# A change to a kernel

A Trainium2 kernel in raw Bass. Each change is traced through the code before it is run; then its result is given, and at the end why.

## The inputs

From the reference program:

~~~python
kernel_name = 'mk_hybrid_d1_jaxref_r8_7645d6'
~~~

The reference program's inputs, by name, type and shape:

~~~text
L0_attn_a_x: float32 [8, 256, 128]
L0_attn_a_Wq: float32 [128, 128]
L0_attn_a_Wk: float32 [128, 128]
L0_attn_a_Wv: float32 [128, 128]
L0_attn_a_Wo: float32 [128, 128]
L0_attn_b_qkv_w: float32 [384, 128]
L0_attn_b_qkv_b: float32 [384]
L0_attn_b_proj_w: float32 [128, 128]
L0_attn_b_proj_b: float32 [128]
L0_ffn_router_w: float32 [64, 128]
L0_ffn_e_bias: float32 [64]
L0_ffn_Wg: float32 [64, 128, 64]
L0_ffn_Wu: float32 [64, 128, 64]
L0_ffn_Wd: float32 [64, 64, 128]
L0_ffn_SWg: float32 [128, 128]
L0_ffn_SWu: float32 [128, 128]
L0_ffn_SWd: float32 [128, 128]
~~~

## The kernel

This version passes the check below. Parts that the changes do not touch are left out, as marked.

~~~python
from contextlib import ExitStack
import concourse.bass as bass
from concourse import mybir
F32 = mybir.dt.float32
F32R = mybir.dt.float32r
ALU = mybir.AluOpType
ACT = mybir.ActivationFunctionType
AX_X = mybir.AxisListType.X
P = 128
B, N = 8, 256
T = B * N
TILES = T // P
H, HD = 16, 8
E, I = 64, 64
# ... lines 15 to 19 left out
UNITS = H // 2
# ... lines 21 to 43 left out
        self.eng, self.sem, self.n = eng, sem, 0
# ... lines 45 to 49 left out
def hybrid(nc, x, consts, wA, wB, bqk, brow, rwT, wexp, out):
    ctx = ExitStack()
    def sem(name):
        return ctx.enter_context(nc.semaphore(name))
    c_d = nc.dram_tensor("routing_coefficients", [E, T], F32, kind="Internal").ap()
    o_d = nc.dram_tensor("heads_by_row", [CHUNKS - 1, 4, VH, T], F32, kind="Internal").ap()
    with ctx:
# ... lines 57 to 222 left out
        s_xnT = sem("xnT_in_psum")
        s_xT = sem("xT_ready")
        s_qk = sem("qk_in_psum")
        s_v = sem("v_in_psum")
        s_vc = sem("v_copied")
        s_sq = sem("squares_ready")
        s_hi = sem("qk_highs_ready")
        s_lo = sem("qk_lows_ready")
        s_nrm = sem("norms_in_psum")
        s_rd = sem("norms_copied")
        s_tab = sem("norm_tables_ready")
        s_tT = sem("tables_transposed")
        s_tq = sem("q_table_ready")
        s_tk = sem("k_table_ready")
        s_selL = sem("selected_left_in_psum")
        s_selR = sem("selected_right_in_psum")
        s_outL = sem("selected_left_copied")
        s_outR = sem("selected_right_copied")
        s_D = sem("diff_in_psum")
        s_N = sem("diff_clamped")
        s_G = sem("reciprocal_in_psum")
        s_X = sem("ratio_ready")
        s_P = sem("ratio_product_ready")
        s_R = sem("roots_ready")
        s_S = sem("root_sum_ready")
        s_W = sem("weights_ready")
        s_pv = sem("pv_in_psum")
        s_ev = sem("pv_copied")
        s_oP = sem("o_token_major_in_psum")
        s_on = sem("o_normalised")
        s_oT = sem("oT_in_psum")
        s_oTs = sem("oT_ready")
        s_wo = sem("projection_in_psum")
        s_ores = sem("attention_added")
        s_pbx = sem("projection_bias_added")
        s_whi = sem("expert_weight_highs_ready")
        s_perm = sem("permutations_ready")
        s_sgn = sem("rotation_signs_ready")
        s_nat = sem("rope_tables_in_psum")
        s_natc = sem("rope_tables_ready")
        s_p1 = sem("q_rope_parts_in_psum")
        s_p2 = sem("k_rope_parts_in_psum")
        s_u = sem("rope_products_ready")
        s_rope = sem("rope_ready")
        s_s1 = sem("b_scores_in_psum")
        s_mx = sem("b_max_read")
        s_ms = sem("b_max_split_ready")
        s_mT = sem("b_maxT_in_psum")
        s_mr = sem("b_maxT_ready")
        s_mq = sem("b_max_rows_in_psum")
        s_q2 = sem("b_shifted_q_ready")
        s_s2 = sem("b_shifted_in_psum")
        s_e = sem("b_weights_ready")
        s_bpv = sem("b_pv_in_psum")
        s_bev = sem("b_pv_copied")
        s_ost = sem("b_heads_stored")
        s_old = sem("b_rows_loaded")
        s_fstat = sem("f_stats_ready")
        s_fstd = sem("f_std_ready")
# ... lines 282 to 287 stand in the diff
        s_xl = sem("x_low_ready")
        s_ch = sem("coefT_ready")
        s_lg = sem("logits_in_psum")
        s_sc = sem("scores_ready")
        s_cf = sem("coef_ready")
        s_cT = sem("coefT_in_psum")
        s_cst = [sem(f"coef_stored{g}") for g in range(2)]
        s_wl = [sem(f"expert_weights_loaded{s}") for s in range(2)]
        s_ws = sem("expert_weights_split")
        s_z = sem("zero_ready")
        s_g = sem("gate_in_psum")
        s_u_ = sem("up_in_psum")
        s_cl = [[sem(f"expert_coefs{side}_loaded{s}") for s in range(4)] for side in range(2)]
        s_sg = sem("silu_ready")
        s_h1 = sem("gate_up_ready")
        s_h = sem("h_ready")
        s_hh = sem("h_hi_ready")
        s_hl = sem("h_lo_ready")
        s_yd = sem("down_done")
        s_yT = sem("yT_ready")
        s_yP = sem("y_token_major_in_psum")
        s_res = sem("residual_added")
        s_dve = sem("dve_steps")
        s_act = sem("act_steps")
        s_pool = sem("pool_steps")
        block = ctx.enter_context(nc.Block())
        def meet(eng, n):
            eng.sem_inc(s_phase, 1)
            eng.wait_ge(s_phase, 5 * n)
        def lap(f, i, g):
            return GROUPS * f + 2 * i + g + 1
        def group(i, g, width=GT):
            return bass.ds(i * (2 * width) + g * width, width)
        def tok(s, m=0, n=N):
            return slice(s * N + m, s * N + m + n)
        def side(g):
            return 3 * (g % 2)
        def unit_b(U):
            G = U // UNITS
            return 4 * (G % 2) + U % UNITS // 2, G // 2, 2 * (U % 2)
        def gtok(g):
            return slice(g * GT, (g + 1) * GT)
        @block.sync
        def _(sp):
            x_tiles = x.rearrange("b (m p) d -> p (b m) d", p=P)
            def load_x(g):
                tiles = slice(g * GTILES, (g + 1) * GTILES)
                sp.dma_start(X[:, tiles, :], x_tiles[:, tiles, :]).then_inc(s_x[g], 16)
            load_x(0)
            sp.dma_start(cst[:, :], consts[:, C_ID:C_ID + P]).then_inc(s_id, 16)
            sp.dma_start(wa[:, :], wA).then_inc(s_wa, 16)
            for g in range(1, GROUPS):
                load_x(g)
            sp.dma_start(wo_b[:, :], wB[:, 3 * P:4 * P]).then_inc(s_in, 16)
            sp.dma_start(pb_s[:, :], brow[0:1, P:2 * P].broadcast_to([P, P])).then_inc(s_in, 16)
            sp.dma_start(eb_s[:, :], brow[0:1, 2 * P:2 * P + E].broadcast_to([P, E])).then_inc(s_in, 16)
            sp.dma_start(rw_s[:, :], rwT).then_inc(s_in, 16)
            def load_coefs(row0, s, side):
                for e in range(2):
# ... lines 347 to 362 left out
            def store_coefs(f, i):
                for g in range(2):
                    sp.wait_ge(s_ch, lap(f, i, g) + CR_GRP)
# ... lines 366 to 404 left out
            for c in range(CHUNKS - 1):
# ... lines 406 to 409 left out
                if c >= 1:
                    sp.wait_ge(s_on, B + c)
# ... lines 412 to 414 left out
            sp.wait_ge(s_q2, 2 * B)
# ... lines 416 to 430 left out
        def _(pe):
# ... lines 432 to 443 left out
            def project_a(g):
                if g == 0:
                    pe.wait_ge(s_wn, 2)
                elif g >= 2:
# ... lines 448 to 458 left out
            def norms_a(g):
# ... lines 460 to 462 left out
                elif g >= 2:
# ... lines 464 to 586 left out
            def o_transposed(s):
                pe.wait_ge(s_on, s + 1)
# ... lines 589 to 596 left out
            def samples_a():
                diff(0)
                recip(0)
                for s in range(B):
                    for u in range(UNITS):
# ... lines 602 to 608 left out
                        if 2 <= s:
                            if u == 3:
                                o_token_major(s - 2)
                            elif u == 5:
                                o_transposed(s - 2)
                            elif u == 7:
# ... lines 615 to 634 left out
            def rope_tables():
                pe.wait_ge(s_perm, 1)
                pe.wait_ge(s_xh, lap(0, 1, 0))
# ... lines 638 to 651 left out
                    pe.wait_ge(s_vc, GROUPS + g)
                pe.wait_ge(s_xT, GROUPS + g + 1)
                mm(bank(1), w2[:, 0, 0, :], b_xT[g % 2][:, :])
                mm(bank(2), w2[:, 0, 1, :], b_xT[g % 2][:, :]).then_inc(s_p1, 1)
                if g >= 1:
                    pe.wait_ge(s_u, 2 * g)
                mm(bank(3), w2[:, 1, 0, :], b_xT[g % 2][:, :])
                mm(bank(0), w2[:, 1, 1, :], b_xT[g % 2][:, :]).then_inc(s_p2, 1)
            def values_b(g):
                pe.wait_ge(s_u, 2 * g + 1)
                for t in range(GTILES):
                    last = mm(bank(1)[:, t * P:(t + 1) * P], b_xT[g % 2][:, t * P:(t + 1) * P], wv_b[:, :])
                last.then_inc(s_v, 1)
            def select_q_b(g):
                pe.wait_ge(s_hi, GROUPS + g + 1)
                pe.wait_ge(s_lo, GROUPS + g + 1)
                q_steps = ((sel[:, S_QH], b_qh[g % 2]), (sel[:, S_QL], b_ql[g % 2]))
                pe.wait_ge(s_outL, 4 * GROUPS + 2 * g)
                select_half(0, q_steps)
                pe.wait_ge(s_outR, 3 * GROUPS + 2 * g)
                select_half(1, q_steps)
            def select_k_b(g):
                k_steps = ((sel[:, S_KH], b_kh[g % 2]), (sel[:, S_KL], b_kl[g % 2]))
                pe.wait_ge(s_outL, 4 * GROUPS + 2 * g + 1)
                select_half(0, k_steps)
                pe.wait_ge(s_outR, 3 * GROUPS + 2 * g + 1)
                select_half(1, k_steps)
            def prepare_b():
                keep_busy(0, 14)
                xn_transposed_b(0)
                project_b(0)
                values_b(0)
                xn_transposed_b(1)
                for g in range(GROUPS):
                    if g + 1 < GROUPS:
                        project_b(g + 1)
                    else:
                        pe.wait_ge(s_u, 2 * GROUPS)
                        pe.wait_ge(s_vc, 2 * GROUPS)
                        b_tiles(-1, 0)
                        keep_busy(2, 8)
                    select_q_b(g)
                    if g + 1 < GROUPS:
                        values_b(g + 1)
                    else:
                        keep_busy(2, 3)
                        b_tiles(-1, 1)
                    if g + 2 < GROUPS:
                        xn_transposed_b(g + 2)
                    select_k_b(g)
            def keep_busy(n, k):
                for _ in range(k):
                    mm(bank(n), sel[:, S_QH].rearrange("p c r -> p (c r)"), sel[:, :].rearrange("p s c r -> p (s c r)"))
            def b_score_step(U, nt, i):
                s, c, j0 = unit_b(U)
                return mm(bank(i)[:, nt * N:(nt + 1) * N], b_qt[rows(j0 + i), c, tok(s, nt * P, P)],
                          b_kt[rows(j0 + i), c, tok(s)], tile_position=(32 * (j0 + i), 0))
            def b_shifted_step(U, mt, i):
# ... lines 710 to 715 stand in the diff
                    pe.wait_ge(s_outL, 4 * GROUPS + 2)
                    pe.wait_ge(s_outR, 3 * GROUPS + 2)
                elif V == 4:
                    pe.wait_ge(s_outL, 4 * GROUPS + 4)
                    pe.wait_ge(s_outR, 3 * GROUPS + 4)
                elif V == UNITS:
                    pe.wait_ge(s_outL, 6 * GROUPS)
                    pe.wait_ge(s_outR, 5 * GROUPS)
                if shifted and U % (UNITS // 2) == 0:
                    pe.wait_ge(s_q2, U // (UNITS // 2) + 1)
                if shifted and U >= 2:
# ... lines 727 to 732 stand in the diff
                    for half in range(MT):
                        if scores:
                            last = b_score_step(V, half, i)
                            if half == MT - 1:
                                last.then_inc(s_s1, 1)
                        if shifted:
                            last = b_shifted_step(U, half, i)
                            if half == MT - 1 and i == 1:
                                last.then_inc(s_s2, 1)
            def b_max_transposed(s):
                pe.wait_ge(s_ms, s + 1)
                if s == 0:
                    pe.wait_ge(s_outR, 5 * GROUPS)
                else:
                    pe.wait_ge(s_q2, 2 * s)
                if s in (4, 6):
                    pe.wait_ge(s_oTs, B + s // 2 - 1)
                elif s in (5, 7):
                    pe.wait_ge(s_ores, B + s // 2 - 1)
                for nt in range(MT):
                    last = pe.transpose(bank(7)[:, nt * P:(nt + 1) * P], mtok[:, nt, :].bitcast(F32), ident)
                last.then_inc(s_mT, 1)
            def b_max_selected(s, half):
                if half == 0:
                    pe.wait_ge(s_mr, s + 1)
                else:
                    pe.wait_ge(s_q2, 2 * s + 1)
                for c in range(2):
                    last = mm(bank(7)[:, c * N:(c + 1) * N], mxs[:, 2 * half + c, :], mxT[:, :])
                last.then_inc(s_mq, 1)
            def b_max_step(V):
                s, at = (V - UNITS) // UNITS, (V - UNITS) % UNITS
                if V >= UNITS and at == 0:
                    b_max_transposed(s)
                elif V >= UNITS and at in (1, 2):
                    b_max_selected(s, at - 1)
            def pv_b(C, half):
                s, c, _ = unit_b(2 * C)
                pe.wait_ge(s_e, 2 * (C + 1))
                if C % 2 == 0 and half == 0 and C >= 2:
                    pe.wait_ge(s_bev, C // 2)
                last = pv(vt, s, c, wr[:, C % CHUNKS, :], bank(6)[:, C % 2 * N:(C % 2 + 1) * N], (half,))
                if half == MT - 1:
                    last.then_inc(s_bpv, 1)
            def samples_b():
                for V in range(2, AHEAD):
                    b_tiles(-1, V)
                    b_max_step(V)
                    if V >= AHEAD - 3:
                        keep_busy(2, 6)
                for U in range(B * UNITS + 3):
                    V = U + AHEAD
                    b_tiles(U, V)
                    if U >= 3:
                        pv_b((U - 3) // 2, (U - 3) % 2)
                    if V < (B + 1) * UNITS:
                        b_max_step(V)
                    if V < B * UNITS:
                        b_path_step(V)
                    else:
                        b_tail_step(U)
            def token_major(half, n):
                for r in range(8):
                    last = pe.transpose(bank(n + r // 4)[:, r % 4 * P:(r % 4 + 1) * P],
                                        o_all[:, 3, :].rearrange("p (l r) -> p r l", r=16)[:, 8 * half + r, :], ident)
                last.then_inc(s_oP, 1)
            def transposed(c, n):
                for j in range(4):
                    last = pe.transpose(bank(n)[:, j * P:(j + 1) * P], b_otok[c % 2][:, j, :], ident)
                last.then_inc(s_oT, 1)
            def projected(c, n):
                pe.wait_ge(s_oTs, B + c + 1)
                for j in range(4):
                    last = mm(bank(n)[:, j * P:(j + 1) * P], b_oT[c % 2][:, j * P:(j + 1) * P], wo_b[:, :])
                last.then_inc(s_wo, 1)
            def b_path_step(V):
                if V in (38, 54):
                    c = (V - 38) // 16
                    pe.wait_ge(s_q2, 2 * (V // UNITS))
                    pe.wait_ge(s_on, B + c + 1)
                    transposed(c, 7)
                elif V in (43, 59):
                    pe.wait_ge(s_q2, 2 * (V // UNITS))
                    projected((V - 43) // 16, 7)
            def b_tail_step(U):
                if U == 53:
                    pe.wait_ge(s_mx, 2 * B * UNITS - 1)
                    f_transposed(1, 0, 0)
                elif U == 55:
                    pe.wait_ge(s_mx, 2 * B * UNITS)
                    f_transposed(1, 0, 1)
                elif U == 56:
# ... lines 825 to 840 stand in the diff
                projected(3, 3)
                f_transposed(1, 1, 0)
                pe.wait_ge(s_ores, B + 3)
                logits(1, 1, 0)
                keep_busy(4, 4)
                f_transposed(1, 1, 1)
                keep_busy(4, 3)
                logits(1, 1, 1)
            def normal_bank(f, i, g):
                return spare(f, i, g) if f == 0 else (0, 1, 7, 6)[2 * i + g]
            def logit_bank(f, i, g):
                at = bank(spare(f, i, g) + 1) if f == 0 else bank(i)[:, g * GTILES * E:(g + 1) * GTILES * E]
                return at[:, 0:GTILES * E]
# ... lines 854 to 860 stand in the diff
                last.then_inc(s_fxnT, 1)
            def logits(f, i, g):
                pe.wait_ge(s_fxT, lap(f, i, g))
                for j in range(GTILES):
                    last = mm(logit_bank(f, i, g)[:, j * E:(j + 1) * E], f_xT[2 * i + g][:, j * P:(j + 1) * P],
                              rw_s[:, :])
                last.then_inc(s_lg, 1)
            def coefs_transposed(f, i):
                pe.wait_ge(s_cf, 2 * f + i + 1)
                for g in range(2):
                    for j in range(GTILES):
                        last = pe.transpose(bank(2 * g + 1)[0:E, j * P:(j + 1) * P],
                                            coef[:, g * GTILES + j, :], ident)
                    last.then_inc(s_cT, 1)
            def gate_up(n, slot, chunk, first):
                cols = slice(chunk * FF_TOK, (chunk + 1) * FF_TOK)
                hi, lo = whi[slot], wlo[slot]
                for b, read, done in ((0, s_sg, s_g), (1, s_h1, s_u_)):
                    if not first:
                        pe.wait_ge(read, n - 1)
                    for k, (l, r) in enumerate(((hi, xh), (hi, xl), (lo, xh))):
                        last = mm(bank(4 + 2 * (chunk % 2) + b), l[:, b * P:(b + 1) * P], r[:, cols],
                                  start=(k == 0), stop=(k == 2))
                    last.then_inc(done, 1)
            def prepare_f(f):
                if f == 0:
                    pe.wait_ge(s_oTs, B)
                    for g in range(2):
                        f_transposed(f, 1, g)
                    pe.wait_ge(s_ores, B)
                    for g in range(2):
                        logits(f, 1, g)
                else:
                    pe.wait_ge(s_ores, B + CHUNKS)
                    pe.wait_ge(s_sc, lap(f, 1, 1))
                coefs_transposed(f, 0)
                if f == 0:
                    rope_tables()
                    pe.wait_ge(s_natc, 1)
                pe.wait_ge(s_sc, lap(f, 1, 1))
                pe.wait_ge(s_xh, lap(f, 1, 1))
                pe.wait_ge(s_xl, FF_STEPS * f + 2)
                pe.wait_ge(s_ws, (PAIRS + 1) * f + 1 + CR_WS)
                for c in range(2):
                    gate_up((PAIRS + 1) * FF_STEPS * f + c, 3, c, True)
                pe.wait_ge(s_z, f + 1)
                for k in range(24):
                    mm(bank(2 * (k % 2)), zr[:, 0:P], zr[:, :], start=True, stop=False, skip_group_check=True)
                pe.wait_ge(s_ch, lap(f, 0, 1) + CR_GRP)
                coefs_transposed(f, 1)
                for g in range(2):
                    pe.wait_ge(s_ch, lap(f, 1, g) + CR_GRP)
                    mm(bank(2 * g + 1), zr[:, 0:P], zr[:, :], start=True, stop=False, skip_group_check=True)
            def experts(f):
                s0 = (PAIRS + 1) * FF_STEPS * f
                w0 = (PAIRS + 1) * f
                p0 = FF_PAIRS * f
                def y(m, slot, side):
                    pe.wait_ge(s_hl, m + (1 + CR_HL))
# ... lines 920 to 967 left out
        def _(act):
# ... lines 969 to 1024 left out
            def prepare_a():
                act.preload_act_table_set("sqrt_and_others")
# ... lines 1027 to 1045 left out
            def samples_a():
# ... lines 1047 to 1062 left out
                act.preload_act_table_set("natural_log_exp_and_others")
                logs(0, 1.0, None, -2.0)
                for half in range(1, 2 * B):
# ... lines 1066 to 1079 left out
                    act.preload_act_table_set("natural_log_exp_and_others")
# ... lines 1081 to 1104 left out
            def highs_b(g):
                for k, hi in enumerate((b_qh, b_kh)):
                    act.wait_ge(s_rope, 2 * g + k + 1)
                    last = act.activation(hi[g % 2][:, :], rope[k][:, :], ACT.Copy)
                last.then_inc(s_hi, 1)
            def select_q_b(g):
                act.wait_ge(s_selL, 4 * GROUPS + 2 * g + 1)
                act.activation(b_qt[:, 0:2, gtok(g)], bank(4, 2).rearrange("p (c n) -> p c n", c=2), ACT.Copy
                               ).then_inc(s_outL, 1)
                if g == GROUPS - 1:
                    act.wait_ge(s_selR, 5 * GROUPS - 1)
                    act.activation(b_qt[:, 2:4, gtok(g)], bank(6, 2).rearrange("p (c n) -> p c n", c=2), ACT.Copy
                                   ).then_inc(s_outR, 1)
            def select_k_b(g):
                act.wait_ge(s_selL, 4 * GROUPS + 2 * g + 2)
                act.activation(b_kt[:, 0:2, gtok(g)], bank(4, 2).rearrange("p (c n) -> p c n", c=2), ACT.Identity,
                               bias=kbias[:, 0:1]).then_inc(s_outL, 1)
                if g == GROUPS - 1:
                    act.wait_ge(s_selR, 5 * GROUPS)
                    act.activation(b_kt[:, 2:4, gtok(g)], bank(6, 2).rearrange("p (c n) -> p c n", c=2), ACT.Identity,
                                   bias=kbias[:, 0:1]).then_inc(s_outR, 1)
            def prepare_b():
                norm_std(1, 0)
                act.wait_ge(s_phase, 5 * 3)
                norm_apply_b(0)
                norm_std(1, 1)
                xT_b(0)
                norm_apply_b(1)
                xT_b(1)
                for g in range(GROUPS):
                    highs_b(g)
                    if g == 0:
                        norm_std(1, 2)
                        norm_std(1, 3)
                    if g + 2 < GROUPS:
                        norm_apply_b(g + 2)
                    select_q_b(g)
                    if g + 2 < GROUPS:
                        xT_b(g + 2)
                    select_k_b(g)
            def samples_b():
                def copy_out(n):
                    s, c, _ = unit_b(4 * n)
                    act.wait_ge(s_bpv, 2 * (n + 1))
                    act.activation(o_all[:, c, tok(s, 0, 2 * N)], bank(6), ACT.Copy).then_inc(s_bev, 1)
                act.preload_act_table_set("natural_log_exp_and_others")
                for U in range(B * UNITS + 3):
                    C = U // 2
                    if U < B * UNITS:
                        act.wait_ge(s_s2, U + 1)
                        if C >= CHUNKS:
                            act.wait_ge(s_bpv, C - CHUNKS + 1)
                        act.activation(wr[:, C % CHUNKS, U % 2 * UC:(U % 2 + 1) * UC], bank(2 + 2 * (U % 2), 2), ACT.Exp,
                                       scale=SCALE_B).then_inc(s_e, 1)
                    if U >= 6 and U % 4 == 2:
                        copy_out((U - 6) // 4)
                    if U in (27, 43):
                        o_transposed_b((U - 27) // 16, 7)
                    elif U == 37:
# ... lines 1164 to 1176 stand in the diff
            def f_norm_rstd(g):
                act.wait_ge(s_fstat, GROUPS + g + 1)
                st.do(act.activation(std[g][:, :], mv[g][:, :, 1], ACT.Ln, bias=eps_s[:, 0:1]))
                st.sync()
                act.activation(rstd[g][:, :], std[g][:, :], ACT.Exp, scale=-0.5).then_inc(s_fstd, 1)
# ... lines 1182 to 1198 stand in the diff
                act.wait_ge(s_fxT, 2 * GROUPS)
                f_high(3)
            def spare(f, i, g):
                return 4 * (i if f == 0 else 1 - i) + 2 * g
            def f_norm_std(f, g):
                act.wait_ge(s_fstat, GROUPS * f + g + 1)
                act.activation(std[g][:, :], mv[g][:, :, 1], ACT.Sqrt, bias=eps_s[:, 0:1]).then_inc(s_fstd, 1)
            def f_norm_apply_group(f, g):
                act.wait_ge(s_foff, GROUPS * f + g + 1)
# ... lines 1208 to 1217 stand in the diff
                act.activation(xh[:, group(i, g)], bank(spare(f, i, g)), ACT.Copy).then_inc(s_xh, 1)
            def f_norm_copy(f, i):
                for g in range(2):
                    f_norm_copy_group(f, i, g)
            def scores(f, i):
                if f == 1:
                    act.wait_ge(s_lg, lap(f, i, 1))
                for g in range(2):
                    act.wait_ge(s_lg, lap(f, i, g))
                    at = bank(spare(f, i, g) + 1) if f == 0 else bank(i)[:, g * GTILES * E:(g + 1) * GTILES * E]
                    act.activation(sc[i][:, g * GTILES:(g + 1) * GTILES, :].rearrange("p t e -> p (t e)"),
                                   at[:, 0:GTILES * E], ACT.Sigmoid).then_inc(s_sc, 1)
            def coef_copies(f, i):
                for g in range(2):
                    act.wait_ge(s_cT, lap(f, i, g))
                    act.wait_ge(s_cst[g], 16 * (2 * f + i) + CR_SCR)
                    act.activation(cT[g][:, :], bank(2 * g + 1)[0:E, :], ACT.Copy).then_inc(s_ch, 1)
            def silu(n, c, sg_used):
                act.wait_ge(s_g, n + 1)
                if sg_used is not None:
                    act.wait_ge(s_h1, sg_used)
                act.activation(sg[c % 2][:, :], bank(4 + 2 * (c % 2)), ACT.Silu).then_inc(s_sg, 1)
            def f_norm_apply_first(f):
                act.wait_ge(s_foff, 3)
                for j in range(GTILES):
                    last = act.activation(f_xn[2][:, j, :], X[:, 2 * GTILES + j, :], ACT.Identity,
                                          bias=f_off[2][:, j:j + 1], scale=rstd[2][:, j:j + 1])
                last.then_inc(s_fxn, 1)
            def f_norm_apply_last(f):
                act.wait_ge(s_foff, 4)
                for j in range(GTILES):
                    last = act.activation(f_xn[3][:, j, :], X[:, 3 * GTILES + j, :], ACT.Identity,
                                          bias=f_off[3][:, j:j + 1], scale=rstd[3][:, j:j + 1])
                last.then_inc(s_fxn, 1)
            def prepare_f(f):
                if f == 0:
                    act.wait_ge(s_fxn, 2)
                    f_norm_apply_first(f)
                    scores(f, 0)
                    f_norm_std(f, 3)
                    f_norm_apply_last(f)
                    act.wait_ge(s_xh, 2)
                    f_norm_copy(f, 1)
                    scores(f, 1)
                coef_copies(f, 0)
                if f == 0:
                    rope_tables()
                for c in range(2):
                    silu((PAIRS + 1) * FF_STEPS * f + c, c, None)
                coef_copies(f, 1)
            def experts(f):
                s0 = (PAIRS + 1) * FF_STEPS * f
                def high(m, ring):
                    act.wait_ge(s_h, m + (1 + CR_H))
                    act.wait_ge(s_yd, m + (CR_YD - 3))
                    act.activation(hh[ring][:, :], hf[ring % 2][:, :], ACT.Copy).then_inc(s_hh, 1)
                p0 = FF_PAIRS * f
                for c in range(2, FF_STEPS):
                    silu(s0 + c, c, s0 + c - 1)
# ... lines 1277 to 1313 left out
        def _(pool):
# ... lines 1315 to 1394 left out
            def samples_b():
                xb = X[:, :, :]
                pool.wait_ge(s_q2, 4)
                pool.tensor_tensor(xb, xb, pb_s[:, :].unsqueeze(1).broadcast_to([P, TILES, P]), ALU.add
                                   ).then_inc(s_pbx, 1)
                for g in range(3):
                    f_norm_apply_b(g)
                    if g == 1:
                        pool.wait_ge(s_q2, 2 * B)
                        prepare_experts(1)
            def f_norm_apply_b(g):
# ... lines 1406 to 1409 left out
                last.then_inc(s_fxn, 1)
# ... lines 1411 to 1450 left out
        def _(dve):
# ... lines 1452 to 1560 left out
            def route_bests(f, i):
                dve.wait_ge(s_sc, lap(f, i, 1))
# ... lines 1563 to 1576 left out
            def route_masks(f, i):
                tiles(lambda j: dve.max(g8[:, j, :], gs[:, j, :]))
                tiles(lambda j: dve.match_replace(gr[:, j, :], g8[:, j, :], gs[:, j, :], -BIG))
                step(dve.tensor_scalar(gm[:, :, :], gr[:, :, 0:8], -BIG, None, ALU.is_equal))
            def route_experts(f, i):
# ... lines 1582 to 1591 left out
                if i == 1:
                    dve.wait_ge(s_cT, lap(f, 0, 1))
# ... lines 1594 to 1598 left out
            def lows(f, i):
                for g in range(2):
                    dve.wait_ge(s_xh, lap(f, i, g))
# ... lines 1602 to 1612 left out
            def f_apply_here(g):
                dve.wait_ge(s_foff, g + 1)
                norm_apply(g, f_xn[g], s_fxn)
# ... lines 1616 to 1630 left out
            def prepare_f(f):
# ... lines 1632 to 1636 left out
                route_masks(f, 1)
# ... lines 1638 to 1640 left out
            def samples_a():
# ... lines 1642 to 1666 left out
                def normalise(s):
# ... lines 1668 to 1673 left out
                    dve.tensor_tensor(otok[:, :, :].rearrange("p m (h d) -> p m h d", d=HD), raw[:, :, :, 0:HD],
                                      rden[:, :, :].unsqueeze(3).broadcast_to([P, MT, H, HD]), ALU.mult
                                      ).then_inc(s_on, 1)
                def transposed(s):
                    dve.wait_ge(s_oT, s + 1)
                    if s >= 1:
                        dve.wait_ge(s_wo, s)
                    dve.tensor_copy(oT[:, :], bank(6)[:, 0:N]).then_inc(s_oTs, 1)
# ... lines 1682 to 1726 left out
                route_masks(0, 0)
# ... lines 1728 to 1777 left out
            def samples_b():
# ... lines 1779 to 1802 left out
                def shift(s, half):
# ... lines 1804 to 1808 left out
                    dve.tensor_tensor(q2[s % 2][:, cs, :], bank(7).rearrange("p (c n) -> p c n", c=2),
                                      b_qt[:, chunk, tok(first, 0, 2 * N)].rearrange("p (c n) -> p c n", c=2),
                                      ALU.add).then_inc(s_q2, 1)
                def normalise(c):
# ... lines 1813 to 1815 left out
                    st.sync()
                    if c >= 2:
                        dve.wait_ge(s_oT, B + c - 1)
                    dve.tensor_tensor(b_otok[c % 2][:, :, :].rearrange("p j (r d) -> p j r d", d=HD),
                                      b_rows[:, :, 0:HD, :].rearrange("p j x r -> p j r x"),
                                      den.unsqueeze(3).broadcast_to([P, 4, 16, HD]), ALU.mult).then_inc(s_on, 1)
                def normalise_last(half):
                    dve.wait_ge(s_oP, B + half + 1)
                    raw = bank(2 + 2 * half, 2).rearrange("p (r j x) -> p r j x", r=8, x=32)
                    den = b_rden[1][:, 8 * half:8 * half + 8, :]
                    st.do(dve.reciprocal(den, raw[:, :, :, HD]))
                    st.sync()
                    dve.wait_ge(s_oT, B + 2)
                    dve.tensor_tensor(b_otok[1][:, :, :].rearrange("p j (r d) -> p r j d", d=HD)
                                      [:, 8 * half:8 * half + 8, :, :], raw[:, :, :, 0:HD],
                                      den.unsqueeze(3).broadcast_to([P, 8, 4, HD]), ALU.mult).then_inc(s_on, 1)
                def residual(c, n):
                    dve.wait_ge(s_wo, B + c + 1)
                    xg = X[:, 4 * c:4 * (c + 1), :]
                    dve.tensor_tensor(xg, xg, bank(n).rearrange("p (t d) -> p t d", d=P), ALU.add
                                      ).then_inc(s_ores, 1)
                def stats_of(g):
                    dve.wait_ge(s_ores, B + g + 1)
                    norm_stats(0, g, s_fstat)
                def offset(g):
                    dve.wait_ge(s_fstd, GROUPS + g + 1)
                    dve.scalar_tensor_tensor(f_off[g][:, :], mv[g][:, :, 0], -1.0, rstd[g][:, :],
                                             ALU.mult, ALU.mult).then_inc(s_foff, 1)
                def copy_xT(g, n):
                    dve.wait_ge(s_fxnT, GROUPS + g + 1)
                    dve.tensor_copy(f_xT[g][:, :], bank(n)).then_inc(s_fxT, 1)
                dve.wait_ge(s_sel, 3)
                for V in range(B * UNITS):
                    if UNITS <= V and V % UNITS == 0:
                        dve.wait_ge(s_ms, V // UNITS)
                    head_max(V)
                    s, at = V // UNITS - 1, V % UNITS
                    if at == UNITS - 1:
                        max_split(s + 1)
                    elif at == 0 and s >= 0:
                        max_rows(s)
                    elif at in (1, 2) and s >= 0:
                        shift(s, at - 1)
                    if V in (37, 53):
                        normalise((V - 37) // 16)
                    elif V in (44, 60):
                        if V == 44:
                            dve.wait_ge(s_pbx, 1)
                        residual((V - 44) // 16, 7)
                    elif V in (45, 61):
                        stats_of((V - 45) // 16)
                    elif V == 52:
                        offset(0)
                max_rows(B - 1)
                offset(1)
                copy_xT(0, 0)
                shift(B - 1, 0)
                shift(B - 1, 1)
                copy_xT(1, 1)
# ... lines 1875 to 1891 stand in the diff
                dve.scalar_tensor_tensor(b_off[g][:, :], mv[g][:, :, 0], -1.0, rstd[g][:, :],
                                         ALU.mult, ALU.mult).then_inc(s_boff, 1)
            def experts(f):
                s0 = (PAIRS + 1) * FF_STEPS * f
                p0 = FF_PAIRS * f
                def gate_up(n, m, c):
                    if c % 2 == 0:
                        dve.wait_ge(s_hl, m + (CR_HL - 1))
                    dve.wait_ge(s_sg, n + 1)
                    dve.wait_ge(s_u_, n + 1)
                    dve.tensor_tensor(hf[c // 2][:, c % 2 * FF_TOK:(c % 2 + 1) * FF_TOK], sg[c % 2][:, :],
                                      bank(5 + 2 * (c % 2)), ALU.mult).then_inc(s_h1, 1)
                def low(m, ring):
                    dve.wait_ge(s_hh, m + 1)
                    dve.wait_ge(s_yd, m + (CR_YD - 3))
                    dve.tensor_tensor(hl[ring][:, :], hf[ring % 2][:, :], hh[ring][:, :], ALU.subtract).then_inc(s_hl, 1)
                def weigh(n, s, side):
                    dve.wait_ge(s_h1, n + 2)
                    dve.tensor_tensor(hf[side][:, :], hf[side][:, :], cbc[s][:, side * FF_PAIR:(side + 1) * FF_PAIR],
                                      ALU.mult).then_inc(s_h, 1)
                for side in range(2):
                    for c in (2 * side, 2 * side + 1):
                        gate_up(s0 + c, p0 + side, c)
                    dve.wait_ge(s_h1, s0 + 2 * side + 2)
                    dve.sem_inc(s_h, 1)
                    if side == 1:
                        low(p0, 2)
                with dve.Fori(0, PAIRS // 4) as i:
                    for s in range(4):
                        for side in range(2):
                            n = i * (4 * FF_STEPS) + (s0 + (s + 1) * FF_STEPS + 2 * side)
                            m = i * 8 + (p0 + 2 * (s + 1) + side)
                            for k in range(2):
                                gate_up(n + k, m, 2 * side + k)
                            dve.wait_ge(s_cl[side][s], i * 32 + (8 * PAIRS * f + 32))
                            weigh(n, s, side)
                            low(m - 1, (2 * (s % 2) + side + 3) % 4)
                low(p0 + FF_PAIRS - 1, 3)
                def residual(c):
                    dve.wait_ge(s_yP, FF_STEPS * f + c + 1)
                    xg = X[:, c * GTILES:(c + 1) * GTILES, :]
                    dve.tensor_tensor(xg, xg, bank(4 + c).rearrange("p (t d) -> p t d", d=P),
                                      ALU.add).then_inc(s_res, 1)
                if f == 1:
                    for c in range(FF_STEPS):
                        residual(c)
                    dve.wait_ge(s_res, FF_STEPS * (f + 1))
                    return
                dve.wait_ge(s_hl, FF_PAIRS + CR_HL)
                dve.sem_inc(s_phase, 1)
                residual(0)
                for c in range(2):
                    dve.wait_ge(s_res, c + 1)
                    norm_stats(1, c, s_stat)
                    residual(c + 1)
                    b_offset(c)
                residual(3)
            dve.sem_inc(s_hl, CR_HL)
            dve.sem_inc(s_h, CR_H)
# ... lines 1951 to 2028 left out
~~~

## The check

Each version is built for the chip and then run in the instruction-level simulator with its race detector on. The run must end, and the outputs must be finite and agree with the reference within bounds. A version can fail by a data race, a semaphore race, a deadlock, NaN or inf, wrong values, a read of memory that it has not written, or a refusal by the build. The simulator fills memory that was never written with NaN and refuses most reads of bytes that still belong to an earlier tile.

## Change 1, to the kernel above

~~~diff
--- before.py
+++ after.py
@@ -282,6 +282,7 @@
         s_foff = sem("f_offsets_ready")
         s_boff = sem("b_offsets_ready")
         s_fxn = sem("f_xn_ready")
+        s_fxl = sem("last_f_xn_ready")
         s_fxnT = sem("f_xnT_in_psum")
         s_fxT = sem("f_xT_ready")
         s_xh = sem("x_high_ready")
@@ -710,6 +711,7 @@
                 s, c, j0 = unit_b(U)
                 return mm(bank(2 + 2 * (U % 2) + i)[:, mt * N:(mt + 1) * N], b_kt[rows(j0 + i), c, tok(s, mt * P, P)],
                           q2[U // UNITS % 2][rows(j0 + i), s % 4, :], tile_position=(32 * (j0 + i), 0))
+            WAITS_FOR_PATH = {39: 4, 46: 3, 47: 4, 55: 4, 62: 3, 63: 4}
             def b_tiles(U, V):
                 shifted, scores = 0 <= U < B * UNITS, V < B * UNITS
                 if V == 0:
@@ -727,6 +729,8 @@
                     pe.wait_ge(s_e, U - 1)
                 if 0 <= U < 12:
                     keep_busy(2 + 2 * (U % 2), 2)
+                elif V in WAITS_FOR_PATH:
+                    keep_busy(2 + 2 * (U % 2), WAITS_FOR_PATH[V])
                 for i in range(2):
                     if scores and V >= 1:
                         pe.wait_ge(s_mx, 2 * (V - 1) + i + 1)
@@ -825,16 +829,14 @@
                     logits(1, 0, 0)
                 elif U == 57:
                     logits(1, 0, 1)
-                elif U == 59:
-                    pe.wait_ge(s_q2, 2 * B)
-                    pe.wait_ge(s_on, B + 3)
-                    transposed(2, 7)
-                elif U == 61:
-                    projected(2, 1)
             def last_of_b():
                 pe.wait_ge(s_bev, 2 * B)
                 token_major(0, 2)
                 token_major(1, 4)
+                pe.wait_ge(s_q2, 2 * B)
+                pe.wait_ge(s_on, B + 3)
+                transposed(2, 7)
+                projected(2, 1)
                 pe.wait_ge(s_on, B + 5)
                 transposed(3, 2)
                 keep_busy(4, 3)
@@ -854,7 +856,10 @@
             def spare(f, i, g):
                 return 4 * (i if f == 0 else 1 - i) + 2 * g
             def f_transposed(f, i, g):
-                pe.wait_ge(s_fxn, lap(f, i, g))
+                if (f, i, g) == (1, 1, 1):
+                    pe.wait_ge(s_fxl, 1)
+                else:
+                    pe.wait_ge(s_fxn, lap(f, i, g))
                 for j in range(GTILES):
                     last = pe.transpose(bank(normal_bank(f, i, g))[:, j * P:(j + 1) * P], f_xn[2 * i + g][:, j, :],
                                         ident)
@@ -1164,13 +1169,8 @@
                         f_norm_rstd(0)
                     elif U == 52:
                         f_norm_rstd(1)
-                    elif U == 58:
+                    elif U == B * UNITS - 1:
                         scores(1, 0)
-                        act.preload_act_table_set("natural_log_exp_and_others")
-                    elif U == 60:
-                        o_transposed_b(2, 7)
-                    elif U == B * UNITS:
-                        f_norm_rstd(2)
             def o_transposed_b(c, n):
                 act.wait_ge(s_oT, B + c + 1)
                 act.activation(b_oT[c % 2][:, :], bank(n), ACT.Copy).then_inc(s_oTs, 1)
@@ -1182,17 +1182,20 @@
             def f_high(g):
                 act.activation(xh[:, gtok(g)], f_xT[g][:, :], ACT.Copy).then_inc(s_xh, 1)
             def last_of_b():
+                act.preload_act_table_set("natural_log_exp_and_others")
                 act.wait_ge(s_fxT, GROUPS + 2)
                 f_high(0)
                 f_high(1)
+                o_transposed_b(2, 7)
                 o_transposed_b(3, 2)
+                f_norm_rstd(2)
+                f_norm_rstd(3)
+                f_norm_apply_group(1, 3)
                 act.wait_ge(s_fxnT, GROUPS + 3)
                 act.activation(f_xT[2][:, :], bank(7), ACT.Copy).then_inc(s_fxT, 1)
-                f_norm_rstd(3)
+                act.preload_act_table_set("sigmoid_and_others")
                 act.wait_ge(s_fxT, GROUPS + 3)
                 f_high(2)
-                f_norm_apply_group(1, 3)
-                act.preload_act_table_set("sigmoid_and_others")
                 act.wait_ge(s_fxnT, 2 * GROUPS)
                 act.activation(f_xT[3][:, :], bank(6), ACT.Copy).then_inc(s_fxT, 1)
                 scores(1, 1)
@@ -1208,10 +1211,7 @@
                 for j in range(GTILES):
                     last = act.activation(f_xn[g][:, j, :], X[:, g * GTILES + j, :], ACT.Identity,
                                           bias=f_off[g][:, j:j + 1], scale=rstd[g][:, j:j + 1])
-                last.then_inc(s_fxn, 1)
-            def f_norm_apply(f, i):
-                for g in (2 * i, 2 * i + 1):
-                    f_norm_apply_group(f, g)
+                last.then_inc(s_fxl, 1)
             def f_norm_copy_group(f, i, g):
                 act.wait_ge(s_fxnT, lap(f, i, g))
                 act.activation(f_xT[2 * i + g][:, :], bank(spare(f, i, g)), ACT.Copy).then_inc(s_fxT, 1)
@@ -1875,17 +1875,17 @@
                 marks()
                 normalise(2)
                 route_bests(1, 0)
+                normalise_last(0)
+                normalise_last(1)
                 route_groups(1, 0)
                 residual(2, 1)
                 stats_of(2)
-                normalise_last(0)
-                normalise_last(1)
-                offset(2)
-                route_masks(1, 0)
                 residual(3, 3)
                 stats_of(3)
+                offset(2)
+                offset(3)
                 lows(1, 0)
-                offset(3)
+                route_masks(1, 0)
             def b_offset(g):
                 norm_scale(1, g)
                 st.sync()
~~~

### Trace

1. Diff, in order.
 - New semaphore `s_fxl`.
 - PE `b_tiles`: `keep_busy` at V in 39, 46, 47, 55, 62, 63; bank 2 or 4.
 - PE: `transposed(2, 7)` and `projected(2, 1)` move from U = 59 and 61 to `last_of_b`, after `token_major`.
 - PE `f_transposed(1,1,1)` waits `s_fxl` 1 instead of `s_fxn` 8.
 - ACT: `scores(1, 0)` moves from U = 58 to U = 63; `o_transposed_b(2, 7)` and `f_norm_rstd(2)` move to `last_of_b`, which is reordered.
 - ACT: `f_norm_apply_group` increments `s_fxl`; `f_norm_apply` is removed.
 - DVE: `normalise_last` moves before `route_groups`; `offset(2)`, `offset(3)`, `lows` and `route_masks` shift.

2. Can the extra `keep_busy` overwrite a bank still being read? It writes `bank(2 + 2 * (U % 2))`, where shifted unit U is about to be written. The last reader is ACT's `Exp` of unit U-2, the (U-1)th increment of `s_e`. Directly in front stands `pe.wait_ge(s_e, U - 1)` under `if shifted and U >= 2`. The tail runs only for V >= 64 and includes U = 53, so AHEAD is at least 11. V = 63 gives a valid U below 64. V = 39 belongs to the loop with `V = U + AHEAD` unless AHEAD exceeds 39, which a tail step at U = 53 does not suggest; with U = -1, `2 + 2 * (U % 2)` would give bank 4. The AHEAD line is left out. The U < 12 branch uses the same operands, and `last_of_b` still reads `sel` later, so the bytes are alive. The following `b_shifted_step` replaces the junk just as it does for U < 12, where `keep_busy` fills the same bank.

3. Does the end of the PE stream wait in a circle? PE order is now: `s_bev` 16, `token_major` 0 and 1 (`s_oP` B+1, B+2), `s_q2` 16, `s_on` 11, `transposed(2,7)` (`s_oT` 11), `projected(2,1)` needing `s_oTs` 11, `s_on` 13, `transposed(3,2)`, `projected(3,3)` needing `s_oTs` 12, then the FFN pieces.
 - `s_bev` 16: ACT `copy_out` at U = 6, 10, ..., 66 is 16 copies.
 - ACT stops at U = 63 in `scores(1,0)` for `s_lg` 5 and 6. PE issues these at U = 56 and 57. Their `s_fxT` 5 and 6 come from DVE `copy_xT`, before DVE reaches `route_bests`. The last `Exp`, at U = 63, precedes `scores`, so ACT blocks no PE tile that `logits` stands behind.
 - DVE `normalise(2)` gives `s_on` 11. `route_bests` waits `s_sc` lap(1,0,1) = 4+0+1+1 = 6, met at U = 63. `normalise_last(0)` and `(1)` then wait `s_oP` 9 and 10, which precede PE's wait for `s_on` 11, and give 12 and 13.
 - ACT `last_of_b`: `f_high(0)`, `f_high(1)` after `s_fxT` 6; `o_transposed_b(2,7)` on `s_oT` 11; `o_transposed_b(3,2)` on `s_oT` 12. Each precedes the PE wait that uses it.
 Up to `projected(3,3)` every wait points backwards.

4. Does the norm chain close? DVE: `residual(2,1)` waits `s_wo` 11 (PE `projected(2,1)`), `stats_of(2)` gives `s_fstat` 7, `residual(3,3)` waits `s_wo` 12, `stats_of(3)` gives 8. ACT `f_norm_rstd(2)` waits 7, `f_norm_rstd(3)` waits 8, giving `s_fstd` 7 and 8. DVE `offset(2)` and `offset(3)` wait those and give `s_foff` 7 and 8. ACT `f_norm_apply_group(1,3)` waits `s_foff` 4+3+1 = 8. None of these needs `f_transposed(1,1,0)`. ACT then waits `s_fxnT` 7, from PE after `s_fxn` 7, Pool's third `f_norm_apply_b`. Its body is left out; its group-2 input is `s_foff` 7, already produced. No cycle.

5. Are the `s_fxn` and `s_fxl` counts right? Pool's three applies for f = 1 make 5, 6, 7; lap(1,1,0) = 4+2+0+1 = 7. The fourth, from ACT, is now on `s_fxl`: one increment, one wait of 1. This matters because ACT now applies group 3 without first seeing `s_fxnT` 7. On a shared semaphore ACT's increment could have stood in for Pool's seventh; the split removes that. The f = 0 path uses `f_norm_apply_first` and `f_norm_apply_last`, which still increment `s_fxn`. No printed call to `f_norm_apply` remains.

6. Could group 3's data be read too early? `f_off[3]` is DVE's, under `s_foff` 8. `rstd[3]` is ACT's own, but DVE waited for `s_fstd` 8 before `s_foff` 8, so its completion is covered. X group 3 is covered because `stats_of(3)` waits `s_ores` 12.

7. PSUM banks, one by one.
 - Bank 7: `shift(B-1,1)` reads it, guarded by `s_q2` 16 before `transposed(2,7)`. ACT's read raises `s_oTs` 11, which PE awaits in `projected(2,1)` before `f_transposed(1,1,0)` writes bank 7.
 - Bank 1: `copy_xT(1,1)` reads it; `logits(1,0,1)` waited `s_fxT` 6 before `projected(2,1)`. `residual(2,1)` reads it, then `s_ores` 11 guards `logits(1,1,0)`.
 - Bank 0: `scores(1,0)` reads later now. Score tiles ended at V = 63, before U = 56's logits; the next printed write is in `prepare_f`, after `s_sc` 8.
 - Banks 2 to 5: `token_major` comes after `s_bev` 16, hence after all `Exp`. `normalise_last` finishes before PE passes `s_on` 13, which guards `transposed(3,2)`, `keep_busy(4,3)` and `projected(3,3)`.
 - Bank 6: the last `copy_out` is covered by `s_bev` 16.
 The Trainium skill's PSUM page states that any two engines on one bank and quadrant collide; every pair here has a wait.

8. SBUF reuse. `b_otok[1]`: `normalise_last` keeps `s_oT` B+2, the transpose of chunk 1. `b_oT[0]`, rewritten by ACT after `s_oT` 11: PE `projected(0)` ran at V = 43, and the skill says matmuls complete in program order, so `s_oT` 11 covers that read. `b_oT[1]` likewise after `projected(1)` at V = 59.

9. DVE order. Does delaying `route_masks` lose `gs`? `residual`, `stats_of`, `offset` and `lows` write X, statistics, `f_off` and `xl` by their printed outputs; some bodies are left out. `normalise_last` between `route_bests` and `route_groups` writes `b_rden[1]` and `b_otok[1]` and includes its own `st.sync()`. `route_masks` still follows `route_groups`, with more steps between.

10. Activation tables: `Exp` of unit 63 precedes the `Sigmoid` of `scores(1,0)`; afterwards only Copy runs until `preload_act_table_set("natural_log_exp_and_others")`, then Ln and Exp, then the sigmoid preload before `scores(1,1)`. Consistent.

11. Weighing: no fault appears on any traced schedule. The riskiest new access is ACT's early write of `f_xn[3]` alongside Pool's `f_xn[2]`; `pe.wait_ge(s_fxl, 1)` together with `s_fxn` 7 closes it. Remaining doubt lies in omitted Pool, SP and routing bodies. The forecast is a pass.

Verdict before the run: it passes the check (chance of passing: 86 in 100).

### Result

The version passed the check.

## Why change 1 passed

A near version failed with a semaphore race:

~~~text
SemaphoreRace: PE (I-3780) waits for semaphore $181 f_xn_ready >= 7, which can be met by Pool (I-5524) (incremented it to 7) and also by Activation (I-5086) (incremented it to 8): on hardware the wait may pass after either.
~~~

From that version to this one:

~~~diff
--- before.py
+++ after.py
@@ -283,4 +283,5 @@
         s_boff = sem("b_offsets_ready")
         s_fxn = sem("f_xn_ready")
+        s_fxl = sem("last_f_xn_ready")
         s_fxnT = sem("f_xnT_in_psum")
         s_fxT = sem("f_xT_ready")
@@ -856,5 +857,8 @@
                 return 4 * (i if f == 0 else 1 - i) + 2 * g
             def f_transposed(f, i, g):
-                pe.wait_ge(s_fxn, lap(f, i, g))
+                if (f, i, g) == (1, 1, 1):
+                    pe.wait_ge(s_fxl, 1)
+                else:
+                    pe.wait_ge(s_fxn, lap(f, i, g))
                 for j in range(GTILES):
                     last = pe.transpose(bank(normal_bank(f, i, g))[:, j * P:(j + 1) * P], f_xn[2 * i + g][:, j, :],
@@ -1208,8 +1212,5 @@
                     last = act.activation(f_xn[g][:, j, :], X[:, g * GTILES + j, :], ACT.Identity,
                                           bias=f_off[g][:, j:j + 1], scale=rstd[g][:, j:j + 1])
-                last.then_inc(s_fxn, 1)
-            def f_norm_apply(f, i):
-                for g in (2 * i, 2 * i + 1):
-                    f_norm_apply_group(f, g)
+                last.then_inc(s_fxl, 1)
             def f_norm_copy_group(f, i, g):
                 act.wait_ge(s_fxnT, lap(f, i, g))
~~~

The easiest place to break is the handover of `f_xn[2]` (Pool) and `f_xn[3]` (Activation) to PE. Before the change, `act.wait_ge(s_fxnT, GROUPS + 3)` stood ahead of `f_norm_apply_group(1, 3)`. That is 7, raised only by `f_transposed(1, 1, 0)` after PE has passed `s_fxn` >= 7, so Activation's increment came after that wait.

The reordering puts the apply first. It then needs only `s_foff` 8, and nothing printed orders it against Pool's third apply. On one shared semaphore either engine could supply the seventh increment.

The near version's message says this: PE (I-3780) waits for `f_xn_ready` >= 7, which Pool (I-5524) or Activation (I-5086) can meet. PE could then transpose `f_xn[2]` before Pool had written it.

The passing version has `last.then_inc(s_fxl, 1)` and `pe.wait_ge(s_fxl, 1)` for (1, 1, 1). After the four increments of f = 0, only Pool's three raise `s_fxn`, to 7. The rule for equal increments such as these is that an increment which a wait does not count must be ordered after that wait or after the increments that it counts. The rest holds by waits such as `s_oTs` 11 before bank 7 is rewritten and `s_ores` 11 before bank 1 is.

The trace in hindsight. The forecast was right, and step 5 decided it: it noticed that Activation no longer sees `s_fxnT` 7 first and that the shared semaphore would have let its increment stand in for Pool's seventh, as the near version's message reports. The recount agrees: lap(1,1,0) = 7, `s_foff` 8, 16 copies for `s_bev`, `s_on` 11 and 13, `s_oTs` 11 and 12. Step 2 inferred a bound on AHEAD, whose line is left out; step 4 rested on Pool's unprinted body and step 9 on unprinted routing bodies. The pass settles those doubts for the simulator; the chip was not run.

To carry over. When a reordering moves one engine's increment ahead of a wait that used to hold it back, check whether another engine increments the same semaphore and whether a lower count can now be met by either; a separate semaphore for the moved producer removes the ambiguity.
